# A change to a kernel

A Trainium2 kernel in raw Bass. Each change is traced through the code before it is run; then its result is given, and at the end why.

## The inputs

From the reference program:

~~~python
kernel_name = 'mk_gnn_resnorm_d2_gnn_r32_5a5948'
~~~

The reference program's inputs, by name, type and shape:

~~~text
x: float32 [3125, 32]
src: int32 [103125]
dst: int32 [103125]
edge_attr_16: float32 [103125, 16]
L0_gnn_Wf1: float32 [80, 64]
L0_gnn_bf1: float32 [64]
L0_gnn_Wf2: float32 [64, 64]
L0_gnn_bf2: float32 [64]
L0_gnn_Wn1: float32 [64, 64]
L0_gnn_bn1: float32 [64]
L0_gnn_Wn2: float32 [64, 32]
L0_gnn_bn2: float32 [32]
L1_gnn_W: float32 [64, 32]
L1_gnn_b: float32 [32]
~~~

## The kernel

This version passes the check below. Parts that the changes do not touch are left out, as marked.

~~~python
import concourse.bass as bass
from concourse import mybir
from contextlib import ExitStack
P = 128
N, F = 3125, 32
E, FE = 103125, 16
HID = 64
NB = 25
NP = NB * P
NPS = NP + P
PAD_NODE = N
TRASH = N + 1
CHUNKS = [(j, min(4, NB - j)) for j in range(0, NB, 4)]
HALVES = [(0, 12), (12, 13)]
G = 4
GS = 6
CS = G * GS
ES = CS * P
NS = -(-E // ES)
NG = NS * GS
EP = NS * ES
HW = HID + 1
SW = F + 1
R = 3
PARTS = 3
XW = PARTS * F
BY_PE = (3, 4, 5)
WIDE = len(BY_PE) * G * P
SHARED = 2
WIDE1 = WIDE - SHARED * P
HOT = 8
PIECES = {2: range(0, 5), 3: range(5, 10), 4: range(10, 15), 5: range(15, 20), 0: range(20, NB)}
EARLY = (2, 3, 4, 5)
TC = 102
EPS = 1e-5
FULLX = N // NB
ELAST = E - (NS - 1) * ES
FULLE, RESTE = ELAST // CS, ELAST % CS
# ... lines 39 to 41 left out
def build(nc, x, src, dst, ea, Wf1, bf1, Wf2, bf2, Wn1, bn1, Wn2, bn2, W, b, out):
    fp32, i32, u32 = mybir.dt.float32, mybir.dt.int32, mybir.dt.uint32
    u16, bf16 = mybir.dt.uint16, mybir.dt.bfloat16
    ALU, ACT, AX = mybir.AluOpType, mybir.ActivationFunctionType, mybir.AxisListType.X
    ds = bass.ds
    SRC, DST = 0, 1
    ctx = ExitStack()
    with ctx:
        def sb(name, shape, dt=fp32):
            return ctx.enter_context(nc.sbuf_tensor(name, shape, dt))
        def pb(name, shape):
            return ctx.enter_context(nc.psum_tensor(name, shape, fp32))
        def sem(name):
            return ctx.enter_context(nc.semaphore(name))
        ends_list = [nc.dram_tensor(f"ends_list{i}", (EP,), u16).ap() for i in range(2)]
        row_table = [nc.dram_tensor(f"row_table{i}", (NP, 2 * HID), fp32).ap() for i in range(2)]
        x1_table = nc.dram_tensor("x1_table", (NP, F), fp32).ap()
        hid_sum = [nc.dram_tensor(f"hid_sum{i}", (NPS, HW), fp32).ap() for i in range(G)]
        nei_sum = [nc.dram_tensor(f"nei_sum{i}", (NPS, SW), fp32).ap() for i in range(G)]
# ... lines 61 to 105 left out
        reach = sb("reach", [P, 4])
        flag = sb("flag", [1, 1], i32)
        ends_bc = [sb(f"ends_bc{i}", [P, 2, ES], u16) for i in range(2)]
        ea_in = [sb(f"ea_in{r}", [P, G, FE]) for r in range(R)]
# ... lines 110 to 116 left out
        def ring(at, depth, width):
            return no_hots[:, at:at + depth * G * width].rearrange("p (r c f) -> p r c f", r=depth, c=G)
# ... lines 119 to 137 left out
        def two(room, rows, at):
            return room[0:rows, at:at + 8 * P].rearrange("k (a n) -> k a n", a=2)
# ... lines 140 to 145 left out
        ps_more = pb("ps_more", [P, 512])
        ps_win = pb("ps_win", [P, 512])
        ps_src = ps_dd[DST] + [ps_more]
        ps_src1 = (ps_src, ps_pre + ps_dd[SRC][0:1])
        def hot_slot(j):
            return j % HOT if j < NB - 1 else HOT
        EA_T = 512 - P
        def x1T(windows):
            return xT if windows else nT
# ... lines 155 to 176 left out
        s_winz = sem("window_bank_zeroed")
        s_flag = sem("flag_made")
        s_ea = [sem(f"ea_landed{r}") for r in range(R)]
        s_win_in = sem("win_rows_landed")
# ... lines 181 to 240 left out
        W_DMAS = 2 * G + 2 + 1 + 1 + 2 + 3 + 2 * PARTS
        NC = len(CHUNKS)
        ENDS_AT = 3
        def plan(windows):
            mine = [g for g in range(GS) if not (windows and g in BY_PE)]
            return mine, R
        def bc_rows(side, s):
            return ends_list[side][ds(s * ES, ES)].rearrange("(a n) -> a n", a=1).to_broadcast([P, ES])
        block = ctx.enter_context(nc.Block())
        @block.sync
        def _(sp):
# ... lines 252 to 264 left out
            def write_rows(side, j0, j1):
                lo = 2 * HID * (1 - side)
                sp.dma_start(row_table[side].rearrange("(p j) f -> p j f", j=NB)[:, j0:j1, :],
                             tables[:, j0:j1, lo:lo + 2 * HID]).then_inc(s_tab[side], 16)
            def write_list(side):
                sp.wait_ge(s_endsTc, 2 * (side + 1))
                sp.dma_start(ends_list[side].rearrange("(t r p) -> r t p", r=TC, p=P), ends_T[side][:, :, :]).then_inc(s_list, 16)
# ... lines 272 to 282 left out
            sp.wait_ge(s_list, 32)
            sp.wait_ge(s_flag, 1)
            fast = sp.value_load(flag[0:1, 0:1], min_val=0, max_val=1)
            def program(windows):
                if windows:
                    sp.wait_ge(s_base, 1)
                def load_ea(n, s, g):
                    sp.wait_ge(s_T, n + 1)
                    cols = slice(g * G, (g + 1) * G)
                    if isinstance(s, int) and s == NS - 1:
                        first, rest = s * ES, min(G, RESTE - g * G)
                        sp.dma_start(ea_in[g % R][0:FULLE, :, :],
# ... lines 295 to 301 left out
                def load_window(s):
                    if windows:
                        first = sp.value_load(base_i[0:1, ds(s, 1)], min_val=0, max_val=NP - P)
                        sp.dma_start(win_rows[:, ds(s % 2, 1), :].rearrange("p a f -> p (a f)"),
                                     row_table[DST][ds(first, P), :]).then_inc(s_win_in, 16)
                def load_ends(s):
                    for side in range(2):
                        sp.dma_start(ends_bc[side][:, ds(s % 2, 1), :].rearrange("p a e -> p (a e)"),
                                     bc_rows(side, s)).then_inc(s_bc[side], 16)
                def supertile(s, first=False):
                    for g in range(GS):
                        load_ea(s * GS + g, s, g)
                        if g == 3 and not (isinstance(s, int) and s == NS - 1):
                            sp.wait_ge(s_pre, s * GS + 1)
                            sp.wait_ge(s_prep, s * GS + 1)
                            load_window(s + 1)
                            load_ends(s + 1)
                load_ends(0)
                if windows:
                    sp.wait_ge(s_tab[DST], 32)
                load_window(0)
                with sp.Fori(0, NS - 1) as s:
                    supertile(s)
                supertile(NS - 1)
                puts = NG if windows else 2 * NG
                for h, (j0, nj) in enumerate(HALVES):
                    for t in range(G):
                        sp.wait_ge(s_put[t], 16 * (1 + puts))
                        sp.dma_start(parts[:, t, j0:j0 + nj, :],
                                     hid_sum[t][0:NP, :].rearrange("(p j) f -> p j f", j=NB)[:, j0:j0 + nj, :]).then_inc(s_parts[h], 16)
                sp.wait_ge(s_x1, 1)
                sp.dma_start(x1_table.rearrange("(p j) f -> p j f", j=NB), x1[:, :, :]).then_inc(s_x1t, 16)
                again = SRC if windows else DST
                sp.wait_ge(s_n[7], NC)
                if windows:
                    sp.wait_ge(s_one, NS * NB)
                sp.dma_start(ends_bc[again][:, 0, :], bc_rows(again, 0)).then_inc(s_bc[again], 16)
                with sp.Fori(1, NS) as s:
                    if windows:
                        sp.wait_ge(s_one1, (s - 1) * NB + 1)
                    else:
                        sp.wait_ge(s_mask1, (s - 1) * GS + 1)
                    sp.dma_start(ends_bc[again][:, ds(s % 2, 1), :].rearrange("p a e -> p (a e)"), bc_rows(again, s)).then_inc(s_bc[again], 16)
                if not windows:
                    for t in range(G):
                        sp.wait_ge(s_put1[t], 16 * (1 + NG))
                        sp.dma_start(parts[:, t, :, 0:SW], nei_sum[t][0:NP, :].rearrange("(p j) f -> p j f", j=NB)).then_inc(s_parts1, 16)
                sp.wait_ge(s_x1t, 16)
                sp.wait_ge(s_y, 1)
                sp.dma_start(out.rearrange("(p j) f -> p j f", j=NB), y[0:FULLX, :, :]).then_inc(s_out, 16)
                sp.wait_ge(s_out, 16)
            with sp.If(fast == 1):
                program(True)
            with sp.Else():
                program(False)
        @block.gpsimd
        def _(pool):
            nc.gpsimd.iota(row_i[:, :], pattern=[[1, P]], base=0, channel_multiplier=0).then_inc(s_iota, 1)
            nc.gpsimd.iota(col_i[:, :], pattern=[[0, 1]], base=0, channel_multiplier=1).then_inc(s_iota, 1)
            nc.gpsimd.iota(node_i[:, :], pattern=[[1, NB]], base=0, channel_multiplier=NB).then_inc(s_iota, 1)
            pool.wait_ge(s_zero, 1)
            for t in range(G):
                pool.dma_start(hid_sum[t].rearrange("(p j) f -> p (j f)", p=P), zrow[:, 0:NPS // P * HW]).then_inc(s_put[t], 16)
            pool.wait_ge(s_tab[SRC], 32)
            for t in range(G):
                pool.wait_ge(s_put[t], 16)
            pool.wait_ge(s_flag, 1)
            fast = pool.value_load(flag[0:1, 0:1], min_val=0, max_val=1)
            def program(windows):
                sides = (SRC,) if windows else (SRC, DST)
                if not windows:
                    pool.wait_ge(s_tab[DST], 32)
                    for t in range(G):
                        pool.dma_start(nei_sum[t].rearrange("(p j) f -> p (j f)", p=P), zrow[:, 0:NPS // P * SW]).then_inc(s_put1[t], 16)
                    for t in range(G):
                        pool.wait_ge(s_put1[t], 16)
                mine, depth = plan(windows)
                k_mine = len(mine)
                def gather(m, o, columns=range(G)):
                    pool.wait_ge(s_idx, m + 1)
                    pool.nop(nofuse=True)
                    for side in sides:
                        for c in columns:
                            pool.indirect_dma_start(
                                out=got[side][:, o % depth, c, :], out_offset=None, in_=row_table[side],
                                in_offset=bass.IndirectOffsetOnAxis(ap=get_idx[side][o % depth][:, c:c + 1], axis=0))\
                                .then_inc(s_got[side][o % depth][c], 16)
                def scatter(n, g):
                    pool.wait_ge(s_sums, n + 1)
                    pool.wait_ge(s_prep, n + 1)
                    for c in range(G):
                        pool.wait_ge(s_put[c], 16 * (len(sides) * n + 1))
                    pool.nop(nofuse=True).then_inc(s_sums_free, 1)
                    for j, side in enumerate(sides):
                        for c in range(G):
                            if j:
                                pool.wait_ge(s_put[c], 16 * (len(sides) * n + 2))
                                pool.nop(nofuse=True)
                            pool.indirect_dma_start(
                                out=hid_sum[c], in_=sums[side][:, g % 2, c, :], in_offset=None,
                                out_offset=bass.IndirectOffsetOnAxis(ap=put_idx[side][g][:, c:c + 1], axis=0),
                                compute_op=ALU.add).then_inc(s_put[c], 16)
                pool.sem_inc(s_sums_free, 1)
                lead = depth - 1
                halves = (range(0, G // 2), range(G // 2, G))
                def first(gather):
                    for o in range(lead):
                        gather(o, o)
                    if windows:
                        gather(lead, lead, halves[0])
                first(gather)
                def step1(s, g):
                    last = isinstance(s, int) and s == NS - 1
                    if g == 0:
                        gather1(s * (R + 1) + R - 1, R - 1, halves[1])
                        if not (isinstance(s, int) and s == 0):
                            pool.wait_ge(s_B1, R + (s - 1) * GS + R + 1)
                        gather1(s * (R + 1) + R, R, range(SHARED))
                    elif not last:
                        o = (g - 1) // 2
                        pool.wait_ge(s_B1, R + s * GS + o + 1)
                        gather1((s + 1) * (R + 1) + o, o, halves[(g - 1) % 2])
                def step(s, g, gather, scatter):
                    if windows:
                        if g == 0:
                            gather(s * k_mine + lead, lead, halves[1])
                        elif not (isinstance(s, int) and s == NS - 1):
                            o = (g - 1) // 2
                            gather((s + 1) * k_mine + o, o, halves[(g - 1) % 2])
                    elif g in mine:
                        o = mine.index(g)
                        if not (isinstance(s, int) and o + lead >= k_mine):
                            gather(s * k_mine + o + lead, (o + lead) % k_mine)
                    if scatter:
                        scatter(s * GS + g, g)
                with pool.Fori(0, NS - 1) as s:
                    for g in range(GS):
                        step(s, g, gather, scatter)
                for g in range(GS):
                    step(NS - 1, g, gather, scatter)
                pool.wait_ge(s_x1t, 16)
                if not windows:
                    pool.sem_inc(s_sums1_free, 1)
                def gather1(m, o, columns=range(G)):
                    pool.wait_ge(s_idx1, m + 1)
                    o = o if windows else o % depth
                    pool.nop(nofuse=True)
                    for c in columns:
                        pool.indirect_dma_start(
                            out=got1[:, o, c, 0:F], out_offset=None, in_=x1_table,
                            in_offset=bass.IndirectOffsetOnAxis(ap=get_idx[SRC][o][:, c:c + 1], axis=0))\
                            .then_inc(s_got1[o][c], 16)
                def scatter1(n, g):
                    pool.wait_ge(s_sums1, n + 1 + 2)
                    pool.wait_ge(s_prep1, n + 1)
                    for c in range(G):
                        pool.wait_ge(s_put1[c], 16 * (n + 1))
                    pool.nop(nofuse=True).then_inc(s_sums1_free, 1)
                    for c in range(G):
                        pool.indirect_dma_start(
                            out=nei_sum[c], in_=sums[DST][:, g % 2, c, 0:SW], in_offset=None,
                            out_offset=bass.IndirectOffsetOnAxis(ap=put_idx[DST][g][:, c:c + 1], axis=0),
                            compute_op=ALU.add).then_inc(s_put1[c], 16)
                first(gather1)
                for g in range(GS):
                    step1(0, g) if windows else step(0, g, gather1, scatter1)
                with pool.Fori(1, NS - 1) as s:
                    for g in range(GS):
                        step1(s, g) if windows else step(s, g, gather1, scatter1)
                for g in range(GS):
                    step1(NS - 1, g) if windows else step(NS - 1, g, gather1, scatter1)
            with pool.If(fast == 1):
                program(True)
            with pool.Else():
                program(False)
        @block.scalar
        def _(act):
            def copy_xT(q):
                act.wait_ge(s_xT, q + 1)
                w = CHUNKS[q][1] * P
                nc.scalar.activation(xT[0:F, q % 2, 0:w], (ps_more, ps_win)[q % 2][0:F, 0:w], ACT.Copy).then_inc(s_xTc, 1)
            both = Wf1[0:2 * F, :].rearrange("(k r) f -> r k f", k=2)
            act.dma_start(Wends[0:F, 0:2 * HID].rearrange("r (k f) -> r k f", k=2), both).then_inc(s_we, 16)
            for k in range(2):
                act.dma_start(Wends[0:F, (2 + k) * HID:(3 + k) * HID], Wf1[F * (1 - k):F * (2 - k), :]).then_inc(s_we, 16)
            act.wait_ge(s_zero, 1)
            for k in range(2):
                act.dma_start(Wends[F:F + 1, k * HID:(k + 1) * HID], bf1.rearrange("(a n) -> a n", a=1)).then_inc(s_we, 16)
            def row(vector):
                return vector.rearrange("(a n) -> a n", a=1)
            C = Wf1[2 * F:2 * F + FE, :]
            weights = [(Wn1s[:, :], Wn1), (bn1s[:, :], bn1.rearrange("(n a) -> n a", a=1)),
                       (Wf2b[0:HID, :], Wf2), (Wf2b[HID:HW, :], row(bf2)), (Wn2b[0:HID, :], Wn2), (Wn2b[HID:HID + 1, :], row(bn2)),
                       (Wself[0:F, :], W[0:F, :]), (Wself[F:F + 1, :], row(b)), (Wnei[0:F, 0:F], W[F:2 * F, :])]
            for k in range(2):
                weights += [(Cblk[c * FE:(c + 1) * FE, c, k * HID:(k + 1) * HID], C) for c in range(G)]
                weights += [(Wsrc[t * F:(t + 1) * F, k * HID:(k + 1) * HID], Wf1[F * (1 - k):F * (2 - k), :])
                            for t in range(PARTS)]
            assert len(weights) == W_DMAS
            copy_xT(0)
            for q, (j0, nj) in enumerate(CHUNKS):
                if q + 1 < NC:
                    copy_xT(q + 1)
                for to, weight in weights[4 * q:4 * q + 4]:
                    act.dma_start(to, weight).then_inc(s_w, 16)
                if nj > 2:
                    act.wait_ge(s_rows, q + 1)
                    nc.scalar.activation(tables[:, j0 + 2:j0 + nj, :],
                                         (ps_pre[1], ps_dd[SRC][1])[q % 2][:, 0:(nj - 2) * 4 * HID]
                                         .rearrange("p (j f) -> p j f", f=4 * HID), ACT.Copy).then_inc(s_rowsa, 1)
                if q - ENDS_AT in (SRC, DST):
                    side = q - ENDS_AT
                    for h in range(2):
                        act.wait_ge(s_endsT, 2 * side + h + 1)
                        nc.scalar.activation(ends_T[side][:, 4 * h:4 * h + 4, :],
                                             ps_dd[DST][h][0:TC, :].rearrange("r (t p) -> r t p", t=4), ACT.Copy).then_inc(s_endsTc, 1)
            act.wait_ge(s_flag, 1)
            fast = act.value_load(flag[0:1, 0:1], min_val=0, max_val=1)
            def program(windows):
                sides = (SRC,) if windows else (SRC, DST)
                def copy_eaT(n, g):
                    act.wait_ge(s_T, R + n + 1)
                    nc.scalar.activation(eaT[:, g % R, :], ps_dd[SRC][(g + 1) % 2][0:G * FE, EA_T:512], ACT.Copy).then_inc(s_Tc, 1)
                mine, depth = plan(windows)
                k_mine = len(mine)
                def relu(n, s, g):
                    if g in mine:
                        act.wait_ge(s_add, s * k_mine + mine.index(g) + 1)
                        before = pre_sum[:, g % 2, :]
                    else:
                        act.wait_ge(s_pre, n + 1)
                        before = ps_pre[g % 2][:, :]
                    nc.scalar.activation(
                        hid[:, g % 2, :, :].rearrange("p c (k f) -> p c k f", k=2)[:, :, :, 0:HID],
                        before.rearrange("p (c k f) -> p c k f", c=G, k=2), ACT.Relu).then_inc(s_hid, 1)
                def copy_xs(s):
                    act.wait_ge(s_xg, HOT + (s + 1) * NB)
                    for k in range(len(BY_PE)):
                        nc.scalar.activation(xs[:, k * G * P:(k + 1) * G * P], ps_src[k][0:XW, :], ACT.Copy).then_inc(s_xgc, 1)
                def col(side, s, g, c):
                    return ends_f[side][:, :].rearrange("p (s c) -> p s c", s=NS)[:, ds(s, 1), g * G + c:g * G + c + 1].rearrange("p a c -> p (a c)")
                def equal(jobs, n, distance, made, room=0):
                    for k, (to, scalars, others) in enumerate(jobs):
                        for c in range(G):
                            last = nc.scalar.activation(apart[room + k][:, c, :], others(c), ACT.Abs, bias=scalars(c), scale=-1.0)
                        last.then_inc(distance, 1)
                    for k, (to, scalars, others) in enumerate(jobs):
                        act.wait_ge(distance, n * len(jobs) + k + 1)
                        c = 0
                        for some in to:
                            last = nc.scalar.activation(some, apart[room + k][:, c:c + some.shape[1], :], ACT.Relu, bias=ones[:, 0:1], scale=-1.0)
                            c += some.shape[1]
                    last.then_inc(made, 1)
                def job_same(side, s, g):
                    return ((same[side][:, g % R, :, :],), lambda c: col(side, s, g, c),
                            lambda c: ends_bc[side][:, ds(s % 2, 1), (g * G + c) * P:(g * G + c + 1) * P].rearrange("p a q -> p (a q)"))
                def job_window(to, s, g):
                    return (to, lambda c: local[:, ds(s, 1), g * G + c:g * G + c + 1].rearrange("p a c -> p (a c)"),
                            lambda c: row_no[:, :])
                def masks(n, s, g):
                    act.wait_ge(s_B, n + 1)
                    for side in sides:
                        act.wait_ge(s_bc[side], 16 * (s + 1))
                    jobs = [job_same(side, s, g) for side in sides]
                    if windows:
                        jobs.append(job_window((in_win[:, g % R, :, :],), s, g))
                    equal(jobs, n, s_apart, s_mask, 2 * (g % 2))
                def copy_sums(n, g):
                    act.wait_ge(s_B, R + n + 1)
                    act.wait_ge(s_sums_free, n + 1)
                    for side in sides:
                        last = nc.scalar.activation(
                            sums[side][:, g % 2, :, :],
                            ps_dd[side][g % 2][:, 0:G * HW].rearrange("p (c f) -> p c f", c=G), ACT.Copy)
                    last.then_inc(s_sums, 1)
# ... lines 577 to 581 left out
                def step(s, g):
                    n = s * GS + g
                    more = not (isinstance(s, int) and g + 2 >= GS)
                    relu(n, s, g)
                    if windows and g == BY_PE[0] - 2:
                        copy_xs(s)
                    if more:
                        masks(n + 2, s + (g + 2) // GS, (g + 2) % GS)
                    copy_sums(n, g)
                    if not (isinstance(s, int) and g + R >= GS):
                        copy_eaT(n + R, (g + R) % GS)
                with act.Fori(0, NS - 1) as s:
# ... lines 594 to 614 left out
                    act.wait_ge(s_x1W, h + 1)
                    nc.scalar.activation(x1W[:, j0:j0 + nj, :], ps_dd[SRC][h][:, 0:nj * F].rearrange("p (j f) -> p j f", j=nj),
                                         ACT.Copy).then_inc(s_x1Wc, 1)
                def masks1(n, s, g):
                    act.wait_ge(s_B1, n + 1)
                    if windows:
                        if g == BY_PE[0]:
                            to = (in_win[:, g % R, 0:SHARED, :], in_win_b[:, 0, SHARED:G, :])
                        else:
                            to = (in_win[:, g % R, :, :] if g in mine else in_win_b[:, BY_PE.index(g), :, :],)
                        equal([job_window(to, s, g)], n, s_apart1, s_mask1, g % R)
                    else:
                        act.wait_ge(s_bc[DST], 16 * (s + 1 + NS))
                        equal([job_same(DST, s, g)], n, s_apart1, s_mask1, g % R)
                def copy_sums1(n, g):
                    act.wait_ge(s_B1, R + n + 1)
                    act.wait_ge(s_sums1_free, n + 1)
                    nc.scalar.activation(
                        sums[DST][:, g % 2, :, 0:SW],
                        ps_dd[DST][g % 2][:, 0:G * SW].rearrange("p (c f) -> p c f", c=G), ACT.Copy).then_inc(s_sums1, 1)
                def copy_xg(s, parity):
                    act.wait_ge(s_xg1, HOT + (s + 1) * NB)
                    act.wait_ge(s_B1, R + s * GS + 1)
                    for k in range(len(BY_PE)):
                        n_cols = min(G, WIDE1 // P - k * G)
                        nc.scalar.activation(xg[:, k * G:k * G + n_cols, 0:XW],
                                             ps_src1[parity][k][:, 0:n_cols * XW].rearrange("p (c f) -> p c f", c=n_cols), ACT.Copy).then_inc(s_xg1c, 1)
                if not windows:
                    act.sem_inc(s_sums1, 2)
                masks1(0, 0, 0)
                masks1(1, 0, 1)
                def step1(s, parity, g):
                    n = s * GS + g
                    if windows and g == BY_PE[0] - 2:
                        copy_xg(s, parity)
                    if not windows:
                        copy_sums1(n, g)
                    if not (isinstance(s, int) and s == NS - 1 and g + 2 >= GS):
                        masks1(n + 2, s + (g + 2) // GS, (g + 2) % GS)
                    if windows and g == GS - 1:
                        act.wait_ge(s_B1, R + n + 1)
                        nc.scalar.activation(win_copy[:, :], ps_win[:, 0:SW], ACT.Copy).then_inc(s_win1c, 1)
                with act.Fori(0, NS // 2 - 1) as pair:
                    for parity in range(2):
                        for g in range(GS):
                            step1(pair * 2 + parity, parity, g)
                for s in (NS - 2, NS - 1):
                    for g in range(GS):
                        step1(s, s % 2, g)
                if not windows:
                    for q, (j0, nj) in enumerate(CHUNKS):
                        act.wait_ge(s_totalT, q + 1)
                        nc.scalar.activation(nT[:, q % 2, 0:nj * P], ps_dd[SRC][q % 2][0:SW, 0:nj * P], ACT.Copy).then_inc(s_totalTc, 1)
                act.wait_ge(s_sq, 2)
                nc.scalar.activation(stat[:, 2, :], stat[:, 1, :], ACT.Sqrt, bias=eps[:, 0:1], scale=1.0 / F).then_inc(s_sqd, 1)
            with act.If(fast == 1):
                program(True)
            with act.Else():
                program(False)
        @block.vector
        def _(dve):
            chain = [0]
            def link(ins):
                chain[0] += 1
                ins.then_inc(s_chain, 1)
                dve.wait_ge(s_chain, chain[0])
            v = nc.vector
            v.memset(ends[DST][:, NS - 1, :], PAD_NODE)
            v.memset(ends[SRC][:, NS - 1, :], PAD_NODE)
            v.memset(xn[96:P, :, :], 0.0)
            v.memset(Cblk[:, :, :], 0.0)
            v.memset(Wends[F:F + 1, :], 0.0)
            v.memset(Wnei[0:F, F:SW], 0.0)
            v.memset(Wnei[F:SW, 0:F], 0.0)
            v.memset(Wnei[F:SW, F:SW], 1.0)
            v.memset(zrow[:, :], 0.0).then_inc(s_zero, 1)
            v.memset(xT[F:F + 1, :, :], 1.0)
            v.memset(ones[:, :], 1.0)
            v.memset(eps[:, :], EPS)
            v.memset(xg[:, :, XW:XW + 1], 1.0)
            v.memset(got1[:, :, :, F:SW], 1.0)
            for k in range(2):
                v.memset(hid[:, :, :, k * HW + HID:(k + 1) * HW], 1.0)
            dve.wait_ge(s_iota, 3)
            v.tensor_copy(row_no[:, :], row_i[:, :])
            v.tensor_copy(node_no[:, :], node_i[:, :])
            link(v.tensor_copy(col_no[:, :], col_i[:, :]))
            v.tensor_scalar(trash[:, :], col_no[:, :], float(TRASH), None, ALU.add)
            v.tensor_scalar(below[:, :], row_no[:, :], col_no[:, 0:1], None, ALU.is_lt)
            v.tensor_scalar(ident[:, :], row_no[:, :], col_no[:, 0:1], None, ALU.is_equal).then_inc(s_const, 1)
            def bases():
                link(v.tensor_scalar(base[:, :], base_in[:, :], float(NP - P), None, ALU.min))
            def distances():
                link(v.tensor_tensor(local[:, :, :], ends[DST][:, :, :],
                                     base[:, :].rearrange("p (s a) -> p s a", a=1).to_broadcast([P, NS, CS]), ALU.subtract))
            def farthest():
                flat = local[:, :, :].rearrange("p s c -> p (s c)")
                v.tensor_reduce(out=reach[:, 0:1], in_=flat, axis=AX, op=ALU.max)
                link(v.tensor_reduce(out=reach[:, 1:2], in_=flat, axis=AX, op=ALU.min))
                v.tensor_scalar(reach[:, 2:3], reach[:, 0:1], P - 0.5, None, ALU.is_gt)
                link(v.tensor_scalar(reach[:, 1:2], reach[:, 1:2], -0.5, None, ALU.is_lt))
                v.tensor_tensor(reach[:, 3:4], reach[:, 1:2], reach[:, 2:3], ALU.add).then_inc(s_reach, 1)
            def floats():
                dve.wait_ge(s_ends, 16 * 8)
                for side in range(2):
                    v.tensor_copy(ends_f[side][:, :], ends[side][:, :, :].rearrange("p s c -> p (s c)")).then_inc(s_endsf, 1)
            between = {1: floats, 2: bases, 3: distances, 4: farthest}
            for q, (j0, nj) in enumerate(CHUNKS):
                dve.wait_ge(s_rows, q + 1)
                w = min(nj, 2)
                v.tensor_copy(tables[:, j0:j0 + w, :], (ps_pre[0], ps_dd[SRC][0])[q % 2][:, 0:w * 4 * HID]
                              .rearrange("p (j f) -> p j f", f=4 * HID)).then_inc(s_rowsd, 1)
                if q in between:
                    between[q]()
            dve.wait_ge(s_far, 1)
            v.tensor_scalar(flag[:, :], ps_win[0:1, 0:1], 0.5, None, ALU.is_lt).then_inc(s_flag, 1)
            v.tensor_copy(base_i[:, :], base[:, :]).then_inc(s_base, 1)
            v.memset(base_before[:, 0:1], 0)
            v.tensor_copy(base_before[:, 1:NS + 1], base[:, :])
            v.tensor_scalar(base_p[:, :], base[:, :], col_no[:, 0:1], None, ALU.add)
            v.memset(hid_win_sum[:, :], 0.0)
            for side in range(2):
                v.tensor_scalar(trash_shift[side][:, :, :], ends[side][:, :, :], -1.0, trash[:, 0:1], ALU.mult, ALU.add)
            def split(whole, part, over, after):
                after(v.tensor_copy(part[0], whole))
                after(v.tensor_tensor(over, whole, part[0], ALU.subtract))
                after(v.tensor_copy(part[1], over))
                return v.tensor_tensor(part[2], over, part[1], ALU.subtract)
            def split_x(whole):
                return split(whole[:, :, :], [xparts[:, :, t * F:(t + 1) * F] for t in range(PARTS)], centred[:, :, :], link)
            split_x(xn).then_inc(s_xp, 1)
            dve.wait_ge(s_flag, 1)
            fast = dve.value_load(flag[0:1, 0:1], min_val=0, max_val=1)
            before = chain[0]
            def program(windows):
                chain[0] = before
                sides = (SRC,) if windows else (SRC, DST)
                mine, depth = plan(windows)
                k_mine = len(mine)
                def copy_idx(s, o, which, signal):
                    for side in which:
                        last = v.tensor_copy(get_idx[side][o % depth][:, :], col(side, s, mine[o]))
                    last.then_inc(signal, 1)
                def col(side, s, g):
                    return ends[side][:, ds(s, 1), g * G:(g + 1) * G].rearrange("p a c -> p (a c)")
                def bcast(side, s, g):
                    return ends_bc[side][:, ds(s % 2, 1), g * G * P:(g + 1) * G * P].rearrange("p a (c q) -> p (a c) q", q=P)
                def rows(small):
                    return small.rearrange("p (a q) -> p a q", a=1).to_broadcast([P, G, P])
                def cols(array, s, g):
                    return array[:, ds(s, 1), g * G:(g + 1) * G].rearrange("p a c -> p (a c)")
                def dedup(side, s, g, after):
                    after(v.tensor_tensor(earlier[:, :, :], same[side][:, g % R, :, :], rows(below[:, :]), ALU.mult))
                    after(v.tensor_reduce(out=dup[:, :], in_=earlier[:, :, :], axis=AX, op=ALU.max))
                    after(v.tensor_tensor(shift[:, :], cols(trash_shift[side], s, g), dup[:, :], ALU.mult))
                    return v.tensor_tensor(put_idx[side][g][:, :], shift[:, :], col(side, s, g), ALU.add)
                LINKS = 3 * len(sides)
                def prep(n, s, g):
                    count = [0]
                    def after(ins):
                        count[0] += 1
                        ins.then_inc(s_link, 1)
                        dve.wait_ge(s_link, n * LINKS + count[0])
                    dve.wait_ge(s_mask, n + 1)
                    for side in sides:
                        last = dedup(side, s, g, after)
                    last.then_inc(s_prep, 1)
                def window_T(n, s, g):
                    if windows:
                        dve.wait_ge(s_bc[DST], 16 * (s + 1))
                        dve.wait_ge(s_B, n + 1)
                        v.tensor_scalar(in_winT[:, g % R, :, :], bcast(DST, s, g), base_p[:, ds(s, 1)], None,
                                        ALU.is_equal).then_inc(s_winT, 1)
                def add(n, s, g):
                    o = mine.index(g)
                    dve.wait_ge(s_pre, n + 1)
                    for side in sides:
                        for c in range(G):
                            dve.wait_ge(s_got[side][o % depth][c], 16 * (s * (k_mine // depth) + o // depth + 1))
                    acc = pre_sum[:, g % 2, :]
                    ins = v.tensor_tensor(acc, ps_pre[g % 2][:, :],
                                          got[SRC][:, o % depth, :, :].rearrange("p c f -> p (c f)"), ALU.add)
                    if not windows:
                        ins.then_inc(s_a, 1)
                        dve.wait_ge(s_a, n + 1)
                        ins = v.tensor_tensor(acc, acc, got[DST][:, o % depth, :, :].rearrange("p c f -> p (c f)"), ALU.add)
                    ins.then_inc(s_add, 1)
                def flush(s, whole, width, at, ready, need, signal):
                    first = dve.value_load(base_before[0:1, ds(s, 1)], min_val=0, max_val=NP - P)
                    dve.wait_ge(ready, need)
                    v.tensor_tensor(whole[0:width, ds(first, P)], whole[0:width, ds(first, P)],
                                    ps_win[0:width, at:at + P], ALU.add).then_inc(signal, 1)
                def one_hots(s, piece, again, used, made):
                    wide = WIDE1 if again else WIDE
                    if piece[0] == 0:
                        dve.wait_ge(s_bc[SRC], 16 * (s + 1 + again))
                    for j in piece:
                        dve.wait_ge(used, s * NB + j + 1)
                        v.tensor_scalar(one_of[:, hot_slot(j), 0:wide],
                                        ends_bc[SRC][:, ds(s % 2, 1), ES - wide:ES].rearrange("p a e -> p (a e)"),
                                        node_no[:, j:j + 1], None, ALU.is_equal).then_inc(made, 1)
                def ahead(s, g, again, used, made):
                    if windows and g in PIECES and not (isinstance(s, int) and g in EARLY):
                        one_hots(s + 1 if g in EARLY else s, PIECES[g], again, used, made)
                def next_idx(s, g, which, signal):
                    o = mine.index(g) + depth
                    if o < k_mine:
                        copy_idx(s, o, which, signal)
                    elif not (isinstance(s, int) and s == NS - 1):
                        copy_idx(s + 1, o - k_mine, which, signal)
                def split_window(s):
                    count = [0]
                    def after(ins):
                        count[0] += 1
                        ins.then_inc(s_split, 1)
                        dve.wait_ge(s_split, s * 3 + count[0])
                    dve.wait_ge(s_win_in, 16 * (s + 1))
                    at = ds(s % 2, 1)
                    split(win_rows[:, at, :].rearrange("p a f -> p (a f)"),
                          [win_parts[:, at, t, :].rearrange("p a f -> p (a f)") for t in range(PARTS)],
                          rest[:, :], after).then_inc(s_winp, 1)
                for o in range(depth):
                    copy_idx(0, o, sides, s_idx)
                window_T(0, 0, 0)
                prep(0, 0, 0)
                if windows:
                    v.memset(ps_win[:, :], 0.0).then_inc(s_winz, 1)
                    split_window(0)
                    for g in EARLY:
                        one_hots(0, PIECES[g], 0, s_xg, s_one)
                    dve.wait_ge(s_w, 16 * W_DMAS)
                    split(Wsrc[:, :], [Wsrc_parts[:, t, :] for t in range(PARTS)], rest[0:XW, :], link).then_inc(s_Wp, 1)
                def step(s, g):
                    n = s * GS + g
                    more = not (isinstance(s, int) and n == NG - 1)
                    if more:
                        window_T(n + 1, s + (g + 1) // GS, (g + 1) % GS)
# ... lines 852 to 858 left out
                    ahead(s, g, 0, s_xg, s_one)
                    if windows and g == 1 and not (isinstance(s, int) and s == NS - 1):
                        split_window(s + 1)
                if windows:
# ... lines 863 to 871 left out
                def add_tables(q):
                    j0, nj = CHUNKS[q]
                    table = [parts[:, t, j0:j0 + nj, :] for t in range(G)]
                    dve.wait_ge(s_parts[j0 >= HALVES[1][0]], 16 * G)
                    v.tensor_tensor(table[0], table[0], table[1], ALU.add)
                    link(v.tensor_tensor(table[2], table[2], table[3], ALU.add))
                    v.tensor_tensor(table[0], table[0], table[2], ALU.add).then_inc(s_psum, 1)
                add_tables(0)
                hid_cols = hid_win_sum[:, :].rearrange("f (p j) -> f j p", j=NB)
                for t in range(NC + 3):
# ... lines 882 to 889 left out
                    if t >= 3:
                        j0, nj = CHUNKS[t - 3]
                        dve.wait_ge(s_n[6], t - 2)
                        v.tensor_tensor(y[:, j0:j0 + nj, :], xn[:, j0:j0 + nj, :],
                                        (ps_more, ps_win)[(t - 3) % 2][:, 0:nj * F].rearrange("p (j f) -> p j f", j=nj),
                                        ALU.add).then_inc(s_n[7], 1)
                def layer_norm(dest, source, turn):
                    y2 = squares
                    def across(small):
                        return small.rearrange("p (j a) -> p j a", a=1).to_broadcast([P, NB, F])
                    link(v.tensor_reduce(out=stat[:, 0, :], in_=source[:, :, :], axis=AX, op=ALU.add))
                    link(v.tensor_scalar(stat[:, 0, :], stat[:, 0, :], 1.0 / F, None, ALU.mult))
                    link(v.tensor_tensor(centred[:, :, :], source[:, :, :], across(stat[:, 0, :]), ALU.subtract))
                    link(v.tensor_tensor(y2[:, :, :], centred[:, :, :], centred[:, :, :], ALU.mult))
                    v.tensor_reduce(out=stat[:, 1, :], in_=y2[:, :, :], axis=AX, op=ALU.add).then_inc(s_sq, 1)
                    dve.wait_ge(s_sqd, turn)
                    link(v.reciprocal(stat[:, 3, :], stat[:, 2, :]))
                    return v.tensor_tensor(dest[:, :, :], centred[:, :, :], across(stat[:, 3, :]), ALU.mult)
# ... lines 908 to 914 left out
                def prep1(n, s, g):
                    count = [0]
                    def after(ins):
                        count[0] += 1
                        ins.then_inc(s_link1, 1)
                        dve.wait_ge(s_link1, n * 3 + count[0])
                    if not windows:
                        dve.wait_ge(s_mask1, n + 1)
                        dedup(DST, s, g, after).then_inc(s_prep1, 1)
                def copy_idx1(s, o):
                    v.tensor_copy(get_idx[SRC][o][:, :], col(SRC, s, o)).then_inc(s_idx1, 1)
# ... lines 926 to 932 left out
                def step1(s, g):
                    n = s * GS + g
                    if g + 1 < GS:
                        prep1(n + 1, s, g + 1)
                    elif not (isinstance(s, int) and s == NS - 1):
                        prep1(n + 1, s + 1, 0)
                    if windows and 1 <= g <= R + 1:
                        for c in range(SHARED if g == R + 1 else G):
                            dve.wait_ge(s_got1[g - 1][c], 16 * (s + 1))
                        if not (isinstance(s, int) and s == NS - 1):
                            copy_idx1(s + 1, g - 1)
                    ahead(s, g, NS, s_xg1, s_one1)
# ... lines 945 to 962 left out
                for h, (j0, nj) in enumerate(HALVES):
                    dve.wait_ge(s_nei, h + 1)
                    at = slice(j0, j0 + nj)
                    made = ps_pre[h][:, 0:nj * SW].rearrange("p (j f) -> p j f", j=nj)
                    link(v.tensor_scalar(stat[:, 0:1, at].rearrange("p a j -> p j a"), made[:, :, F:SW], 1.0, None, ALU.max))
                    link(v.reciprocal(stat[:, 1, at], stat[:, 0, at]))
                    link(v.tensor_tensor(y[:, at, :], made[:, :, 0:F],
# ... lines 970 to 979 left out
        def _(pe):
            pe.wait_ge(s_const, 1)
            pe.wait_ge(s_x, 16)
            def x_T(q):
                j0, nj = CHUNKS[q]
                for j in range(nj):
                    last = nc.tensor.transpose((ps_more, ps_win)[q % 2][0:F, j * P:(j + 1) * P], xn[:, j0 + j, :], ident[:, :])
                last.then_inc(s_xT, 1)
            def turn_ends(side):
                pe.wait_ge(s_endsf, side + 1)
                for h in range(2):
                    if side:
                        pe.wait_ge(s_endsTc, h + 1)
                    for t in range(4):
                        first = (4 * h + t) * TC
                        last = nc.tensor.transpose(ps_dd[DST][h][0:TC, t * P:(t + 1) * P], ends_f[side][:, first:first + TC], ident[:, :])
                    last.then_inc(s_endsT, 1)
# ... lines 997 to 1012 left out
            pe.wait_ge(s_reach, 1)
            nc.tensor.matmul(ps_win[0:1, 0:1], reach[:, 3:4], ones[:, 0:1], start=True, stop=True).then_inc(s_far, 1)
            pe.wait_ge(s_rowsd, NC)
            pe.wait_ge(s_rowsa, NC - 1)
            pe.wait_ge(s_flag, 1)
            fast = pe.value_load(flag[0:1, 0:1], min_val=0, max_val=1)
            def program(windows):
                sides = (SRC,) if windows else (SRC, DST)
# ... lines 1021 to 1023 left out
                def ea_T(n, s, g):
                    loads = s * (GS // R) + g // R + 1
                    if isinstance(s, int) and s == NS - 1:
                        loads += g // R + 1
                    pe.wait_ge(s_ea[g % R], 16 * loads)
                    pe.nop(nofuse=True)
                    nc.tensor.transpose(
                        ps_dd[SRC][(g + 1) % 2][0:G * FE, EA_T:512],
                        ea_in[g % R][:, :, :].rearrange("p c f -> p (c f)"), ident[:, :]).then_inc(s_T, 1)
# ... lines 1033 to 1056 left out
                def ahead(s, g, made, used, product):
                    if windows and g in PIECES and not (isinstance(s, int) and s == NS - 1 and g in EARLY):
                        for j in PIECES[g]:
                            pe.wait_ge(made, (s + 1 if g in EARLY else s) * NB + j + 1)
                            product(j).then_inc(used, 1)
                def columns(j):
                    for k in range(len(BY_PE)):
                        last = nc.tensor.matmul(ps_src[k][0:XW, :], xparts[:, j, :], one_of[:, hot_slot(j), k * G * P:(k + 1) * G * P],
                                                start=j == 0, stop=j == NB - 1)
                    return last
                def rows(j, banks):
                    columns = WIDE1 // P
                    for c in range(columns):
                        last = nc.tensor.matmul(banks[c // G][:, c % G * XW:(c % G + 1) * XW], one_of[:, hot_slot(j), c * P:(c + 1) * P],
                                                xparts[:, j, :], start=j == 0 and c % G == 0,
                                                stop=j == NB - 1 and (c % G == G - 1 or c == columns - 1))
                    return last
                def use(n, s, g):
                    pe.wait_ge(s_hid, n + 1)
                    if g + R < GS:
                        ea_T(n + R, s, g + R)
                    elif not (isinstance(s, int) and s == NS - 1):
                        ea_T(n + R, s + 1, g + R - GS)
                    pe.wait_ge(s_mask, n + 1)
                    if windows:
                        if g == 0:
                            pe.wait_ge(s_win_free, s + 1)
                        for c in range(G):
                            nc.tensor.matmul(ps_win[0:HW, 0:P], hid[:, g % 2, c, 0:HW], in_win[:, g % R, c, :],
                                             start=g == 0 and c == 0, stop=g == GS - 1 and c == G - 1)
                    for side in sides:
# ... lines 1088 to 1092 left out
                def turn(s):
                    pe.wait_ge(s_win1c, s + 1)
                    pe.nop(nofuse=True)
                    nc.tensor.transpose(ps_win[0:SW, P:2 * P], win_copy[:, :], ident[:, :]).then_inc(s_win1n, 1)
                pe.wait_ge(s_w, 16 * W_DMAS)
                if windows:
# ... lines 1099 to 1110 left out
                def step(s, g):
                    n = s * GS + g
                    end = isinstance(s, int) and s == NS - 1
                    if g + 1 < GS:
                        pre(n + 1, s, g + 1)
                    elif not end:
                        pre(n + 1, s + 1, 0)
                    use(n, s, g)
                    if windows and PIECES.get(g, (1,))[0] == 0:
                        pe.wait_ge(s_xgc, (s + 1) * len(BY_PE))
                    ahead(s, g, s_one, s_xg, columns)
# ... lines 1122 to 1127 left out
                for t in range(NC + 3):
# ... lines 1129 to 1144 left out
                    if t >= 3:
# ... lines 1146 to 1149 left out
                        for j in range(CHUNKS[q][1]):
                            last = nc.tensor.matmul((ps_more, ps_win)[q % 2][:, j * F:(j + 1) * F], uT[:, q % 2, j * P:(j + 1) * P],
                                                    Wn2b[:, :], start=True, stop=True)
                        last.then_inc(s_n[6], 1)
                pe.wait_ge(s_x1, 1)
                def x1_T(q):
                    j0, nj = CHUNKS[q]
                    for j in range(nj):
                        last = nc.tensor.transpose(ps_pre[q % 2][0:F, j * P:(j + 1) * P], x1[:, j0 + j, :], ident[:, :])
                    last.then_inc(s_x1T, 1)
                x1_T(0)
                for q, (j0, nj) in enumerate(CHUNKS):
# ... lines 1162 to 1164 left out
                    for j in range(j0, j0 + nj):
                        h = int(j >= HALVES[1][0])
                        at = (j - HALVES[h][0]) * F
                        last = nc.tensor.matmul(ps_dd[SRC][h][:, at:at + F], x1T(windows)[:, q % 2, (j - j0) * P:(j - j0 + 1) * P],
# ... lines 1169 to 1171 left out
                def use1(n, s, g):
# ... lines 1173 to 1184 left out
                    for c in range(by_pool):
                        if windows:
                            last = nc.tensor.matmul(ps_win[:, 0:SW], in_win[:, g % R, c, :], got1[:, slot, c, :],
                                                    start=g == 0 and c == 0, stop=False)
                        else:
                            last = nc.tensor.matmul(ps_dd[DST][g % 2][:, c * SW:(c + 1) * SW], same[DST][:, g % R, c, :],
                                                    got1[:, slot, c, :], start=True, stop=True)
                    if by_pool < G:
                        k = BY_PE.index(g)
                        pe.wait_ge(s_xg1c, s * len(BY_PE) + k + 1)
                        for c in range(by_pool, G):
                            for t in range(PARTS):
                                width = SW if t == PARTS - 1 else F
                                last = nc.tensor.matmul(ps_win[:, 0:width], in_win_b[:, k, c, :], xg[:, k * G + c - SHARED, t * F:t * F + width],
                                                        start=False, stop=g == GS - 1 and c == G - 1 and t == PARTS - 1)
                    last.then_inc(s_B1, 1)
# ... lines 1201 to 1207 left out
                def step1(s, parity, g):
                    if not windows:
                        pe.wait_ge(s_sums1, s * GS + g + 1)
                    if windows and g == 0:
                        turn(s)
                    banks = ps_src1[(parity + (g in EARLY)) % 2]
                    ahead(s, g, s_one1, s_xg1, lambda j: rows(j, banks))
                    use1(s * GS + g, s, g)
# ... lines 1216 to 1222 left out
                def products(j0, nj, columns):
                    for j in range(j0, j0 + nj):
                        h = int(j >= HALVES[1][0])
                        at = (j - HALVES[h][0]) * SW
                        last = nc.tensor.matmul(ps_pre[h][:, at:at + SW], columns(j), Wnei[:, :], start=True, stop=True)
                    if j0 + nj in (HALVES[1][0], NB):
                        last.then_inc(s_nei, 1)
# ... lines 1230 to 1237 left out
                    def total_T(q):
                        j0, nj = CHUNKS[q]
                        for j in range(nj):
                            last = nc.tensor.transpose(ps_dd[SRC][q % 2][0:SW, j * P:(j + 1) * P], total[:, j0 + j, :], ident[:, :])
                        last.then_inc(s_totalT, 1)
# ... lines 1243 to 1252 left out
_INS = ['x', 'src', 'dst', 'edge_attr_16', 'L0_gnn_Wf1', 'L0_gnn_bf1', 'L0_gnn_Wf2', 'L0_gnn_bf2', 'L0_gnn_Wn1',
        'L0_gnn_bn1', 'L0_gnn_Wn2', 'L0_gnn_bn2', 'L1_gnn_W', 'L1_gnn_b']
_OUTS = [((N, F), 'float32')]
def kernel(**inputs):
# ... lines 1257 to 1262 left out
    for name in _INS:
        a = _np.ascontiguousarray(inputs[name])
        arrays[f"in_{name}_dram"] = a
        args.append(nc.dram_tensor(f"in_{name}_dram", a.shape, _mybir.dt.from_np(a.dtype), kind="ExternalInput").ap())
    for i, (shape, dtype) in enumerate(_OUTS):
        dt = _mybir.dt.from_np(_np.dtype(dtype))
        args.append(nc.dram_tensor(f"out_{i}_dram", shape, dt, kind="ExternalOutput").ap())
# ... lines 1270 to 1274 left out
~~~

## The check

Each version is built for the chip and then run in the instruction-level simulator with its race detector on. The run must end, and the outputs must be finite and agree with the reference within bounds. A version can fail by a data race, a semaphore race, a deadlock, NaN or inf, wrong values, a read of memory that it has not written, or a refusal by the build. The simulator fills memory that was never written with NaN and refuses most reads of bytes that still belong to an earlier tile.

## Change 1, to the kernel above

~~~diff
--- before.py
+++ after.py
@@ -430,7 +430,7 @@
                             gather((s + 1) * k_mine + o, o, halves[(g - 1) % 2])
                     elif g in mine:
                         o = mine.index(g)
-                        if not (isinstance(s, int) and o + lead >= k_mine):
+                        if not (isinstance(s, int) and s == NS - 1 and o + lead >= k_mine):
                             gather(s * k_mine + o + lead, (o + lead) % k_mine)
                     if scatter:
                         scatter(s * GS + g, g)
@@ -727,7 +727,7 @@
                 if q in between:
                     between[q]()
             dve.wait_ge(s_far, 1)
-            v.tensor_scalar(flag[:, :], ps_win[0:1, 0:1], 0.5, None, ALU.is_lt).then_inc(s_flag, 1)
+            v.tensor_scalar(flag[:, :], ps_win[0:1, 0:1], -1.0, None, ALU.is_lt).then_inc(s_flag, 1)
             v.tensor_copy(base_i[:, :], base[:, :]).then_inc(s_base, 1)
             v.memset(base_before[:, 0:1], 0)
             v.tensor_copy(base_before[:, 1:NS + 1], base[:, :])
~~~

### Trace

1. Hunks in order.
   - Hunk 1, Pool `step`: the skip test for the look-ahead gather gains `s == NS - 1`. It touches the gather index `m`, slots `o % depth`, and through `gather1` the buffers `got1`, `get_idx[SRC]`, `s_idx1` and `s_got1`.
   - Hunk 2, DVE: the threshold for `flag` goes from 0.5 to -1.0. It touches `ps_win[0:1, 0:1]`, `flag`, and the branch taken by all five engines.

2. Value of `flag`. `reach[:, 3:4]` is the sum of two comparison results, so each lane is 0, 1 or 2. The matmul with `ones` gives a count of at least 0, and `is_lt` -1.0 gives 0. Every engine therefore loads 0 and runs `program(False)`. The operand is still one PSUM input with an immediate, so legality is unchanged. The engines agree on the branch.

3. Sizes: NS = 34, NG = 204. With `windows` false, `mine` is 0..5, `k_mine` = 6, `depth` = 3, `lead` = 2.

4. Hunk 1, first pass. In `Fori(0, NS - 1)` s is a register, so all gathers run: m = n + 2. At s = 33, g = 4 and 5 are skipped, and m ends at 203. With m = 0, 1 from `first`, that is 204 gathers. This pass is unaffected.

5. Hunk 1, second pass. `step(0, g, gather1, scatter1)` passes the Python int 0. The old test skipped g = 4, 5, leaving m = 6, 7 missing. The new test issues `gather1(6, 0)` and `gather1(7, 1)`; s = 1 goes on with m = 8. The count is 204 again, with slots 0, 1, 2 in turn.

6. Can `gather1(n + 2)` overwrite a `got1` slot that `use1(n - 1)` still reads? Pool step n - 1 ended in `scatter1(n - 1)`, waiting `s_sums1` ≥ n + 2. ACT began with `sem_inc(s_sums1, 2)`, so n copies are done. `copy_sums1(n - 1)` waited `s_B1` ≥ R + n, which puts `use1(n - 1)` behind it. Closed.

7. First-pass gather counts: `add` waits 16 * (2s + o // 3 + 1) per slot and side. Slot 0 is loaded at o = 0 and 3, so at s = 0 the waits are 16 and 32; at s = 33, 1072 and 1088. Closed.

8. Scatter counts: two adds per n into `hid_sum[c]`. `scatter` waits 16 * (2n + 1), then 16 * (2n + 2) before DST, so equal rows never overlap. SP waits 16 * 409 = 16 * (1 + 408). `nei_sum`: zeroing plus 204 adds, and SP waits 16 * 205. Closed.

9. Can a `sums` slot be refilled under a scatter? `copy_sums(2)` waits `s_sums_free` ≥ 3: the initial 1 plus the nops of scatters 0 and 1. The latter follows `s_put` ≥ 48, meaning scatter 0 is complete on both sides. `s_sums1_free` has the same form.

10. `put_idx[side][g]` is rewritten by `prep(n + 6)`. Its `s_mask` comes from `masks(n + 6)`, in ACT step n + 4 after `copy_sums(n + 3)`, which needs scatter n + 2's nop; scatter n has landed. In the second pass `masks1(n + 6)` follows `copy_sums1(n + 4)`. Closed.

11. `same[DST]` in the second pass: `masks1(n)` overwrites what `prep1(n - 3)` read. It follows `copy_sums1(n - 2)`, needing the nop of `scatter1(n - 3)`, which waited `s_prep1` ≥ n - 2. `use1(n - 3)` is covered by `s_B1` ≥ n + 1. Closed.

12. DVE links: two `dedup` calls make six links, matching `LINKS` = 6. In `add` the second sum waits `s_a` ≥ n + 1, closing the same-engine read-after-write that the Trainium skill's Vector engine page warns is unsafe without a semaphore.

13. `ends_bc[DST]`: the first pass makes 34 loads, and `masks1` waits 16 * (s + 35). SP issues load s after `s_mask1` ≥ (s - 1) * 6 + 1, so load s - 1 has landed and the readers of s - 2 are finished.

14. Start of the second pass: PE needs `s_sums1` ≥ 1, given by the increment of 2. ACT runs `masks1(0)` and `masks1(1)` before its first `s_B1` wait. No cycle shows.

15. Left out: the room layout of `no_hots`, the setting of `nT`'s row F (used as `x1T(False)`), the DVE lines for `s_idx1`, and much of `pre` and `use1`. These carry no verdict.

16. Weighing: the whole run moves to the general branch, whose one printed miscount is the one hunk 1 removes. The riskiest new access is `gather1(6, 0)` into `got1`, closed by the `s_sums1` wait in `scatter1`. The forecast is a pass, with residual risk in the unprinted fallback lines.

Verdict before the run: it passes the check (chance of passing: 68 in 100).

### Result

The version passed the check.

## Why change 1 passed

A near version deadlocked:

~~~text
DeadlockException: Deadlock detected!
simulate(): machine quiescent with 5 timeline(s) still parked — deadlock:
  Core 0: PL waits for ACT, ACT waits for PE, PE waits for PL.
  The program has branches, so an instruction said to be still to come may never run.
  Core 0: PL is stuck at I-2148 (RegisterAlu, just after kernel.py:450): l1_sums_ready (Sem228) is 8 and must be >= 9. ACT I-4718 (Activation, kernel.py:632) adds 1 on each pass of its loop, and ACT is stuck in that loop at I-4958; 23 more instructions would add to it.
[cut]
~~~

From that version to this one:

~~~diff
--- before.py
+++ after.py
@@ -431,5 +431,5 @@
                     elif g in mine:
                         o = mine.index(g)
-                        if not (isinstance(s, int) and o + lead >= k_mine):
+                        if not (isinstance(s, int) and s == NS - 1 and o + lead >= k_mine):
                             gather(s * k_mine + o + lead, (o + lead) % k_mine)
                     if scatter:
~~~

Hunk 2 compares a count that is never negative with -1.0, so `flag` is 0 and every engine takes `program(False)`. There the second pass calls `step(0, g, gather1, scatter1)` with a Python 0, which is where the version could most easily break. The near version's test, `isinstance(s, int) and o + lead >= k_mine`, treated that first supertile like the last one: with `lead` 2 and `k_mine` 6 it skipped `gather1` for m = 6 and 7, and s = 1 went on with m = 8.

The message fits. `l1_sums_ready` is 8, which is the initial 2 plus copies 0 to 5. PL needs 9, which is `n + 1 + 2` in `scatter1` for n = 6. ACT's copy 6 needs PE's product 6, and PE waits for PL, likely on the missing gather 6; PE's own wait is in left-out lines.

`s == NS - 1` confines the skip to s = 33, so 2 + 202 = 204 gathers are issued, one per group. The first pass was unaffected: its s is a register in the loop and 33 at the end.

The starting kernel holds the same old test. It passed because its run took the windows branch, whose second pass uses `step1`. The deciding rule comes from the code and the message.

On a chip. No chip run of this version is shown, and a pass in the simulator leaves that open.

The trace in hindsight. Step 5 decided it: it found the two missing gathers, m = 6 and 7, and the count of 204, which is the cause the near run shows.

Step 14 is false: "ACT runs `masks1(0)` and `masks1(1)` before its first `s_B1` wait". `masks1` itself opens with `act.wait_ge(s_B1, n + 1)`, so ACT first waits for 1 and 2. The run ended, so those values do arrive.

Steps 6 and 11 rest on left-out lines that must raise `s_B1` by R ahead of the products. The pass settles, for this simulator run, the doubts of step 15 about the unprinted fallback lines. The other recounted numbers agree.

To carry over. When a change sends a run down a branch not taken before, check that a skip meant for the last trip, guarded by `isinstance(s, int)`, does not also catch a peeled first trip, and count the issued gathers against the groups consumed.
